# A change to a kernel

A Trainium2 kernel in Tile. Each change is traced through the code before it is run; then its result is given, and at the end why.

## The kernel

This version passes the check below.

~~~python
from contextlib import ExitStack
import concourse.bass as bass
import concourse.tile as tile
from concourse import mybir
from concourse.masks import make_identity
from concourse._compat import with_exitstack
FP = mybir.dt.float32
AF = mybir.ActivationFunctionType
ALU = mybir.AluOpType
P = 128
L = 256
DM = 128
NH = 2
NS = 16
DTR = 8
KC = 4
TB = 512
NSEQ = TB // L
NTT = TB // P
NE = 8
NF = 4
NC = 2
NU = NS // NC * NH
UPE = NU // NE
LAG = 3
EPS = 1e-5
@with_exitstack
def kernel_body(
    ctx: ExitStack,
    tc: tile.TileContext,
    x: bass.AP,
    in_wT: bass.AP,
    conv_w: bass.AP,
    conv_b: bass.AP,
    xp_wT: bass.AP,
    dt_wT: bass.AP,
    dt_b: bass.AP,
    A_log: bass.AP,
    D: bass.AP,
    out_wT: bass.AP,
    g1: bass.AP,
    b1: bass.AP,
    g2: bass.AP,
    b2: bass.AP,
    w1T: bass.AP,
    fb1: bass.AP,
    w2T: bass.AP,
    fb2: bass.AP,
    Wg: bass.AP,
    Wu: bass.AP,
    Wd: bass.AP,
    out: bass.AP,
):
    nc = tc.nc
    NG = x.shape[0] // TB
    xg = x.rearrange("(g c p) d -> g p c d", p=P, c=NTT)
    og = out.rearrange("(g c p) d -> g p c d", p=P, c=NTT)
    const = ctx.enter_context(tc.tile_pool(name="const", bufs=1))
    act = ctx.enter_context(tc.tile_pool(name="act", bufs=2))
    scan = ctx.enter_context(tc.tile_pool(name="scan", bufs=2))
    small = ctx.enter_context(tc.tile_pool(name="small", bufs=4))
    dram = ctx.enter_context(tc.tile_pool(name="dram", bufs=2, space=bass.MemoryType.DRAM))
    ps = ctx.enter_context(tc.tile_pool(name="ps", bufs=5, space=bass.MemoryType.PSUM))
    ps_acc = ctx.enter_context(tc.tile_pool(name="ps_acc", bufs=1, space=bass.MemoryType.PSUM))
    def psum(name):
        return ps.tile([P, TB], FP, tag="ps", name=name)
    def tmp(name):
        return act.tile([P, TB], FP, tag="tmp", bufs=10, name=name)
    def load(name, shape, src):
        t = const.tile(shape, FP, tag=name, name=name)
        nc.scalar.dma_start(out=t, in_=src)
        return t
    def column(name, src, n):
        return load(name, [P, n], src.rearrange("(n p) -> p n", p=P))
    x_tiles = {}
    def load_x(g):
        x_tiles[g] = act.tile([P, NTT, DM], FP, tag="xt", bufs=3, name=f"xt{g}")
        nc.sync.dma_start(out=x_tiles[g], in_=xg[g])
    load_x(0)
    g1_sb = column("g1", g1, 1)
    b1_sb = column("b1", b1, 1)
    inw = load("inw", [P, 2 * NH * P], in_wT)
    cw = load("cw", [P, NH, KC], conv_w.rearrange("(h p) k -> p h k", p=P))
    cb = column("cb", conv_b, NH)
    xpw = load("xpw", [P, NH, DTR + 2 * NS], xp_wT.rearrange("(h p) r -> p h r", p=P))
    dtw = load("dtw", [DTR, NH * P], dt_wT)
    dtb = column("dtb", dt_b, NH)
    A_sb = load("A", [P, NH, NS], A_log.rearrange("(h p) n -> p h n", p=P))
    D_sb = column("D", D, NH)
    outw = load("outw", [P, NH, DM], out_wT.rearrange("(h p) d -> p h d", p=P))
    g2_sb = column("g2", g2, 1)
    b2_sb = column("b2", b2, 1)
    w1 = load("w1", [P, NF * P], w1T)
    fb1_sb = column("fb1", fb1, NF)
    w2 = load("w2", [P, NF, DM], w2T.rearrange("(f p) d -> p f d", p=P))
    fb2_bc = load("fb2", [P, DM], fb2.partition_broadcast(P))
    wg = const.tile([P, NE, NF * P], FP, tag="wg", name="wg")
    wu = const.tile([P, NE, NF * P], FP, tag="wu", name="wu")
    wd = const.tile([P, NE, NF, DM], FP, tag="wd", name="wd")
    def load_expert(e):
        nc.sync.dma_start(out=wg[:, e, :], in_=Wg[e])
        nc.sync.dma_start(out=wu[:, e, :], in_=Wu[e])
        nc.sync.dma_start(out=wd[:, e], in_=Wd[e].rearrange("(f p) d -> p f d", p=P))
    ident = const.tile([P, P], FP, tag="ident", name="ident")
    make_identity(nc, ident)
    mhalf = const.tile([P, NTT], FP, tag="mhalf", name="mhalf")
    nc.gpsimd.memset(mhalf, -0.5)
    nc.scalar.activation(A_sb, A_sb, AF.Exp)
    nc.vector.tensor_scalar(A_sb, A_sb, -1.0, None, ALU.mult)
    nc.vector.tensor_scalar(cw, cw, 0.5, None, ALU.mult)
    nc.vector.tensor_scalar(cb, cb, 0.5, None, ALU.mult)
    def layernorm(src, dst, name):
        st = small.tile([P, NTT, 6], FP, tag="st", name=f"st_{name}")
        mv = small.tile([P, NTT, 2], FP, tag="mv", name=f"mv_{name}")
        for c in range(NTT):
            nc.vector.bn_stats(st[:, c, :], src[:, c, :])
        for c in range(NTT):
            nc.vector.bn_aggr(mv[:, c, :], st[:, c, :])
        ve = small.tile([P, NTT], FP, tag="ve", name=f"ve_{name}")
        nc.vector.tensor_scalar(ve, mv[:, :, 1], EPS, None, ALU.add)
        rs = small.tile([P, NTT], FP, tag="rs", name=f"rs_{name}")
        nc.gpsimd.tensor_tensor(rs, ve, mhalf, ALU.pow)
        for c in range(NTT):
            nc.vector.tensor_scalar(
                dst[:, c, :], src[:, c, :], mv[:, c, 0:1], rs[:, c : c + 1], ALU.subtract, ALU.mult
            )
    def transpose(src, name):
        pt = psum(name)
        for c in range(NTT):
            nc.tensor.transpose(pt[:, bass.ts(c, P)], src[:, c, :], ident)
        return pt
    def as4(t):
        return t.rearrange("p (c d) -> p c d", d=DM)
    state = {}
    def stage_a(g):
        xt = x_tiles[g]
        xh = tmp(f"xh{g}")
        layernorm(xt, as4(xh), f"a{g}")
        pt = transpose(as4(xh), f"pxn{g}")
        xn = tmp(f"xn{g}")
        nc.scalar.activation(xn, pt, AF.Identity, bias=b1_sb[:, 0:1], scale=g1_sb[:, 0:1])
        yield
        xpad = act.tile([P, NH, NSEQ, L + KC - 1], FP, tag="xpad", bufs=1, name=f"xpad{g}")
        nc.gpsimd.memset(xpad[:, :, :, 0 : KC - 1], 0.0)
        xc = act.tile([P, NH, TB], FP, tag="xc", name=f"xc{g}")
        zg = act.tile([P, NH, TB], FP, tag="zg", name=f"zg{g}")
        for h in range(NH):
            pi = psum(f"pi{g}_{h}")
            nc.tensor.matmul(pi, lhsT=inw[:, bass.ts(h, P)], rhs=xn, start=True, stop=True)
            nc.scalar.copy(xpad[:, h, :, KC - 1 :], pi.rearrange("p (b l) -> p b l", b=NSEQ))
            hc = tmp(f"hc{g}_{h}")
            hv = hc.rearrange("p (b l) -> p b l", b=NSEQ)
            nc.vector.tensor_scalar(
                hv, xpad[:, h, :, 0:L], cw[:, h, 0:1], cb[:, h : h + 1], ALU.mult, ALU.add
            )
            for k in range(1, KC):
                nc.vector.scalar_tensor_tensor(
                    hv, xpad[:, h, :, k : k + L], cw[:, h, k : k + 1], hv, ALU.mult, ALU.add
                )
            th = tmp(f"th{g}_{h}")
            nc.scalar.activation(th, hc, AF.Tanh)
            nc.vector.scalar_tensor_tensor(xc[:, h, :], th, 1.0, hc, ALU.add, ALU.mult)
        for h in range(NH):
            pz = psum(f"pz{g}_{h}")
            nc.tensor.matmul(pz, lhsT=inw[:, bass.ts(NH + h, P)], rhs=xn, start=True, stop=True)
            tz = tmp(f"tz{g}_{h}")
            nc.scalar.activation(tz, pz, AF.Tanh, scale=0.5)
            nc.vector.scalar_tensor_tensor(zg[:, h, :], tz, 1.0, pz, ALU.add, ALU.mult)
        yield
        pd = psum(f"pd{g}")
        R = DTR + 2 * NS
        for h in range(NH):
            nc.tensor.matmul(pd[0:R, :], lhsT=xpw[:, h, :], rhs=xc[:, h, :], start=(h == 0), stop=(h == NH - 1))
        dbc = act.tile([R, TB], FP, tag="dbc", bufs=1, name=f"dbc{g}")
        nc.scalar.copy(dbc, pd[0:R, :])
        bc = dram.tile([2 * NS, TB], FP, tag="bc", name=f"bc{g}")
        nc.sync.dma_start(out=bc, in_=dbc[DTR:R, :])
        dt = act.tile([P, NH, TB], FP, tag="dt", name=f"dt{g}")
        u = act.tile([P, NH, TB], FP, tag="u", name=f"u{g}")
        ee = act.tile([P, NH, TB], FP, tag="ee", bufs=1, name=f"ee{g}")
        for h in range(NH):
            pv = psum(f"pv{g}_{h}")
            nc.tensor.matmul(pv, lhsT=dtw[:, bass.ts(h, P)], rhs=dbc[0:DTR, :], start=True, stop=True)
            nc.scalar.activation(ee[:, h, :], pv, AF.Abs, bias=dtb[:, h : h + 1])
            nc.scalar.activation(dt[:, h, :], pv, AF.Relu, bias=dtb[:, h : h + 1])
            nc.scalar.activation(ee[:, h, :], ee[:, h, :], AF.Exp, scale=-1.0)
            ww = tmp(f"ww{g}_{h}")
            nc.vector.tensor_scalar(ww, ee[:, h, :], 1.0, 1.0, ALU.add, ALU.subtract)
            nc.vector.tensor_sub(ww, ee[:, h, :], ww)
            nc.vector.tensor_add(dt[:, h, :], dt[:, h, :], ww)
        nc.scalar.activation(ee, ee, AF.Ln, bias=1.0)
        nc.vector.tensor_add(dt, dt, ee)
        nc.vector.tensor_mul(u, dt, xc)
        state[g] = dict(xc=xc, zg=zg, dt=dt, u=u, bc=bc)
    def unit_front(g, i):
        s = state[g]
        n0, h = (i // NH) * NC, i % NH
        if h == 0:
            for what, r0 in (("B", n0), ("C", NS + n0)):
                t = scan.tile([P, NC, TB], FP, tag=what, name=f"{what}{g}_{i}")
                nc.sync.dma_start(out=t, in_=s["bc"][r0 : r0 + NC, :].partition_broadcast(P))
                s[what, n0] = t
        dA = scan.tile([P, NC, TB], FP, tag="dA", name=f"dA{g}_{i}")
        for j in range(NC):
            nc.scalar.activation(dA[:, j, :], s["dt"][:, h, :], AF.Exp, scale=A_sb[:, h, n0 + j : n0 + j + 1])
        nc.gpsimd.memset(dA.rearrange("p n (b l) -> p (n b) l", l=L)[:, :, 0:1], 0.0)
        dBx = scan.tile([P, NC, TB], FP, tag="dBx", bufs=3, name=f"dBx{g}_{i}")
        nc.gpsimd.tensor_tensor(
            dBx, s["B", n0], s["u"][:, h : h + 1, :].to_broadcast([P, NC, TB]), ALU.mult
        )
        s["dA", i], s["dBx", i] = dA, dBx
    def unit_back(g, i):
        s = state[g]
        n0, h = (i // NH) * NC, i % NH
        dA, dBx = s.pop(("dA", i)), s.pop(("dBx", i))
        if n0 == 0:
            s["y", h] = ps_acc.tile([P, TB], FP, tag=f"y{h}", name=f"y{g}_{h}")
        hs = dBx.rearrange("p n t -> p (n t)")
        nc.vector.tensor_tensor_scan(hs, dA.rearrange("p n t -> p (n t)"), hs, 0.0, ALU.mult, ALU.add)
        nc.vector.tensor_mul(dBx, dBx, s["C", n0])
        for j in range(NC):
            nc.tensor.matmul(
                s["y", h], lhsT=ident, rhs=dBx[:, j, :], start=(n0 + j == 0), stop=(n0 + j == NS - 1)
            )
    def stage_c(g):
        s = state[g]
        xt = x_tiles[g]
        yt = act.tile([P, NH, TB], FP, tag="yt", bufs=1, name=f"yt{g}")
        for h in range(NH):
            nc.vector.scalar_tensor_tensor(
                yt[:, h, :], s["xc"][:, h, :], D_sb[:, h : h + 1], s["y", h], ALU.mult, ALU.add
            )
            nc.gpsimd.tensor_tensor(yt[:, h, :], yt[:, h, :], s["zg"][:, h, :], ALU.mult)
        po = psum(f"po{g}")
        for c in range(NTT):
            for h in range(NH):
                nc.tensor.matmul(
                    po[:, bass.ts(c, P)], lhsT=yt[:, h, bass.ts(c, P)], rhs=outw[:, h, :],
                    start=(h == 0), stop=(h == NH - 1),
                )
        x1 = tmp(f"x1{g}")
        xtf = xt.rearrange("p c d -> p (c d)")
        nc.vector.scalar_tensor_tensor(x1, po, 0.5, xtf, ALU.mult, ALU.add)
        yield
        xh = tmp(f"x1h{g}")
        layernorm(as4(x1), as4(xh), f"b{g}")
        pt = transpose(as4(xh), f"ph{g}")
        h2 = tmp(f"h2{g}")
        nc.scalar.activation(h2, pt, AF.Identity, bias=b2_sb[:, 0:1], scale=g2_sb[:, 0:1])
        res = tmp(f"res{g}")
        nc.gpsimd.tensor_tensor(res, x1, xtf, ALU.add)
        nc.gpsimd.tensor_tensor(
            as4(res), as4(res), fb2_bc[:, :].unsqueeze(1).to_broadcast([P, NTT, DM]), ALU.add
        )
        r = act.tile([P, NF, TB], FP, tag="r", bufs=1, name=f"r{g}")
        for f in range(NF):
            pf = psum(f"pf{g}_{f}")
            nc.tensor.matmul(pf, lhsT=w1[:, bass.ts(f, P)], rhs=h2, start=True, stop=True)
            nc.scalar.activation(r[:, f, :], pf, AF.Relu, bias=fb1_sb[:, f : f + 1])
        yield
        po = psum(f"pff{g}")
        for c in range(NTT):
            for f in range(NF):
                nc.tensor.matmul(
                    po[:, bass.ts(c, P)], lhsT=r[:, f, bass.ts(c, P)], rhs=w2[:, f, :],
                    start=(f == 0), stop=(f == NF - 1),
                )
        nc.vector.tensor_add(res, po, res)
        x2 = act.tile([P, NTT, DM], FP, tag="x2", name=f"x2{g}")
        layernorm(as4(res), x2, f"c{g}")
        pt = transpose(x2, f"px2{g}")
        x2T = act.tile([P, TB], FP, tag="x2T", name=f"x2T{g}")
        nc.scalar.copy(x2T, pt)
        state[g] = dict(x2=x2, x2T=x2T)
    def expert(g, e):
        s = state[g]
        if e == 0:
            s["acc"] = ps_acc.tile([P, TB], FP, tag="acc", name=f"acc{g}")
        hT = [None] * NF
        def up(f):
            pg = psum(f"pg{g}_{e}_{f}")
            nc.tensor.matmul(pg, lhsT=wg[:, e, bass.ts(f, P)], rhs=s["x2T"], start=True, stop=True)
            pu = psum(f"pu{g}_{e}_{f}")
            nc.tensor.matmul(pu, lhsT=wu[:, e, bass.ts(f, P)], rhs=s["x2T"], start=True, stop=True)
            th = act.tile([P, TB], FP, tag="eth", name=f"eth{g}_{e}_{f}")
            nc.scalar.activation(th, pg, AF.Tanh, scale=0.5)
            hT[f] = act.tile([P, TB], FP, tag="hT", bufs=4, name=f"hT{g}_{e}_{f}")
            nc.vector.scalar_tensor_tensor(hT[f], th, 1.0, pg, ALU.add, ALU.mult)
            nc.vector.tensor_mul(hT[f], hT[f], pu)
        def down(f):
            nc.tensor.matmul(
                s["acc"], lhsT=wd[:, e, f, :], rhs=hT[f],
                start=(e == 0 and f == 0), stop=(e == NE - 1 and f == NF - 1),
            )
        up(0)
        for f in range(1, NF):
            up(f)
            down(f - 1)
        down(NF - 1)
    def stage_e(g):
        s = state.pop(g)
        ao = tmp(f"ao{g}")
        nc.scalar.mul(ao, s["acc"], 0.5)
        pt = transpose(as4(ao), f"pao{g}")
        y = tmp(f"fin{g}")
        nc.vector.tensor_add(y, pt, s["x2"].rearrange("p c d -> p (c d)"))
        ot = act.tile([P, NTT, DM], FP, tag="ot", name=f"ot{g}")
        layernorm(as4(y), ot, f"e{g}")
        nc.sync.dma_start(out=og[g], in_=ot)
    for _ in stage_a(0):
        pass
    unit_front(0, 0)
    ahead = iter(())
    behind = iter(())
    for slot in range((NG + 1) * NE + LAG):
        g, i = divmod(slot, NE)
        if g < NG:
            if i == 0:
                behind = stage_c(g - 1) if g > 0 else iter(())
            if i == LAG:
                ahead = stage_a(g + 1) if g + 1 < NG else iter(())
            if i == LAG - 1 and g + 1 < NG:
                load_x(g + 1)
        elif i == 0 and g == NG:
            behind = stage_c(g - 1)
        for k in range(i * UPE, (i + 1) * UPE):
            if g < NG:
                if k + 1 < NU:
                    unit_front(g, k + 1)
                elif g + 1 < NG:
                    for _ in ahead:
                        pass
                    unit_front(g + 1, 0)
                unit_back(g, k)
        if slot < NE:
            load_expert(slot)
        next(behind, None)
        next(ahead, None)
        m, e = divmod(slot - NE - LAG, NE)
        if 0 <= m < NG:
            expert(m, e)
            if e == NE - 1:
                stage_e(m)
def kernel(**inputs):
    import numpy as _np
    import concourse.bacc as _bacc
    import concourse.tile as _tile
    from concourse import mybir as _mybir
    from concourse.bass_utils import run_bass_kernel_spmd as _run
    a = {k: _np.asarray(v) for k, v in inputs.items()}
    B, S, H = a["L0_attn_x"].shape
    arrays = {
        "x": a["L0_attn_x"].reshape(B * S, H),
        "in_wT": a["L0_attn_in_proj_w"].T,
        "conv_w": a["L0_attn_conv_w"][:, 0, :],
        "conv_b": a["L0_attn_conv_b"],
        "xp_wT": a["L0_attn_x_proj_w"].T,
        "dt_wT": a["L0_attn_dt_proj_w"].T,
        "dt_b": a["L0_attn_dt_proj_b"],
        "A_log": a["L0_attn_A_log"],
        "D": a["L0_attn_D"],
        "out_wT": a["L0_attn_out_proj_w"].T,
        "g1": a["L0_attn_ln1_g"],
        "b1": a["L0_attn_ln1_b"],
        "g2": a["L0_attn_ln2_g"],
        "b2": a["L0_attn_ln2_b"],
        "w1T": a["L0_attn_ffn_w1"].T,
        "fb1": a["L0_attn_ffn_b1"],
        "w2T": a["L0_attn_ffn_w2"].T,
        "fb2": a["L0_attn_ffn_b2"],
        "Wg": a["L0_ffn_Wg"],
        "Wu": a["L0_ffn_Wu"],
        "Wd": a["L0_ffn_Wd"],
    }
    arrays = {f"in_{k}_dram": _np.ascontiguousarray(v) for k, v in arrays.items()}
    nc = _bacc.Bacc("TRN2", target_bir_lowering=False, num_devices=1)
    args = [
        nc.dram_tensor(k, v.shape, _mybir.dt.from_np(v.dtype), kind="ExternalInput").ap()
        for k, v in arrays.items()
    ]
    args.append(nc.dram_tensor("out_0_dram", (B * S, H), FP, kind="ExternalOutput").ap())
    with _tile.TileContext(nc) as tc:
        kernel_body(tc, *args)
    r = _run(nc, [arrays], core_ids=[0])
    return _np.asarray(r.results[0]["out_0_dram"]).reshape(B, S, H)
~~~

## The check

Each version is built for the chip and then run in the instruction-level simulator with its race detector on. The run must end, and the outputs must be finite and agree with the reference within bounds. A version can fail by a data race, a semaphore race, a deadlock, NaN or inf, wrong values, a read of memory that it has not written, or a refusal by the build. The simulator fills memory that was never written with NaN and refuses most reads of bytes that still belong to an earlier tile. Tile gives a tile its slot at its first write; tiles of one tag take their slots in the order in which the code first writes them, while other ready work may be reordered; a deadlock over slots is found when the kernel is built. The race detector takes semaphore waits and drains, with what follows from them, as order. Queue order serves between TensorE's matmuls and transposes, except in the row-tile case below; on another engine it does not order a compute instruction's write after an earlier compute instruction's read, whatever the distance. It also counts as data races, when nothing orders them, two engines on one PSUM bank and 32-partition quadrant, reads included; two matmuls from different row tiles of one tiling mode into one bank and quadrant; and two Pool instructions in which different Q7 cores both read or both write the same 16 partitions, the cores being counted from each operand's start partition. A wait on an engine's compute instruction covers its earlier compute instructions. Most reads of SBUF or PSUM bytes last written under another tensor's name are refused, padding included.

## Change 1, to the kernel above

~~~diff
--- before.py
+++ after.py
@@ -20,10 +20,16 @@
 NE = 8
 NF = 4
 NC = 2
-NU = NS // NC * NH
-UPE = NU // NE
-LAG = 3
+NK = NH * NS
+NJ = NE * NF
+AHEAD = 2
+LAG_Y = 2
+LAG_D = 2
+FETCH = 4
+START_A = 15
 EPS = 1e-5
+FAR = 3e38
+SLOW = 1e-30
 @with_exitstack
 def kernel_body(
     ctx: ExitStack,
@@ -57,15 +63,14 @@
     og = out.rearrange("(g c p) d -> g p c d", p=P, c=NTT)
     const = ctx.enter_context(tc.tile_pool(name="const", bufs=1))
     act = ctx.enter_context(tc.tile_pool(name="act", bufs=2))
-    scan = ctx.enter_context(tc.tile_pool(name="scan", bufs=2))
+    scan = ctx.enter_context(tc.tile_pool(name="scan", bufs=3))
     small = ctx.enter_context(tc.tile_pool(name="small", bufs=4))
     dram = ctx.enter_context(tc.tile_pool(name="dram", bufs=2, space=bass.MemoryType.DRAM))
-    ps = ctx.enter_context(tc.tile_pool(name="ps", bufs=5, space=bass.MemoryType.PSUM))
-    ps_acc = ctx.enter_context(tc.tile_pool(name="ps_acc", bufs=1, space=bass.MemoryType.PSUM))
-    def psum(name):
-        return ps.tile([P, TB], FP, tag="ps", name=name)
-    def tmp(name):
-        return act.tile([P, TB], FP, tag="tmp", bufs=10, name=name)
+    ps = ctx.enter_context(tc.tile_pool(name="ps", bufs=1, space=bass.MemoryType.PSUM))
+    def bank(tag, name, bufs=1):
+        return ps.tile([P, TB], FP, tag=tag, bufs=bufs, name=name)
+    def wide(tag, name, bufs):
+        return act.tile([P, TB], FP, tag=tag, bufs=bufs, name=name)
     def load(name, shape, src):
         t = const.tile(shape, FP, tag=name, name=name)
         nc.scalar.dma_start(out=t, in_=src)
@@ -76,6 +81,7 @@
     def load_x(g):
         x_tiles[g] = act.tile([P, NTT, DM], FP, tag="xt", bufs=3, name=f"xt{g}")
         nc.sync.dma_start(out=x_tiles[g], in_=xg[g])
+    ctx.enter_context(tc.manual_schedule())
     load_x(0)
     g1_sb = column("g1", g1, 1)
     b1_sb = column("b1", b1, 1)
@@ -106,10 +112,12 @@
     mhalf = const.tile([P, NTT], FP, tag="mhalf", name="mhalf")
     nc.gpsimd.memset(mhalf, -0.5)
     nc.scalar.activation(A_sb, A_sb, AF.Exp)
-    nc.vector.tensor_scalar(A_sb, A_sb, -1.0, None, ALU.mult)
+    nc.vector.tensor_scalar(A_sb, A_sb, SLOW, -1.0, ALU.max, ALU.mult)
     nc.vector.tensor_scalar(cw, cw, 0.5, None, ALU.mult)
     nc.vector.tensor_scalar(cb, cb, 0.5, None, ALU.mult)
-    def layernorm(src, dst, name):
+    def as4(t):
+        return t.rearrange("p (c d) -> p c d", d=DM)
+    def norm_stats(src, name):
         st = small.tile([P, NTT, 6], FP, tag="st", name=f"st_{name}")
         mv = small.tile([P, NTT, 2], FP, tag="mv", name=f"mv_{name}")
         for c in range(NTT):
@@ -120,227 +128,389 @@
         nc.vector.tensor_scalar(ve, mv[:, :, 1], EPS, None, ALU.add)
         rs = small.tile([P, NTT], FP, tag="rs", name=f"rs_{name}")
         nc.gpsimd.tensor_tensor(rs, ve, mhalf, ALU.pow)
-        for c in range(NTT):
-            nc.vector.tensor_scalar(
-                dst[:, c, :], src[:, c, :], mv[:, c, 0:1], rs[:, c : c + 1], ALU.subtract, ALU.mult
+        return mv, rs
+    def norm_shift(stats, name):
+        mv, rs = stats
+        nb = small.tile([P, NTT], FP, tag="nb", name=f"nb_{name}")
+        nc.vector.scalar_tensor_tensor(nb, mv[:, :, 0], -1.0, rs, ALU.mult, ALU.mult)
+        return rs, nb
+    def norm_apply(src, dst, scale):
+        rs, nb = scale
+        for c in range(NTT):
+            nc.scalar.activation(
+                dst[:, c, :], src[:, c, :], AF.Identity, bias=nb[:, c : c + 1], scale=rs[:, c : c + 1]
             )
     def transpose(src, name):
-        pt = psum(name)
+        pt = bank("pm", name)
         for c in range(NTT):
             nc.tensor.transpose(pt[:, bass.ts(c, P)], src[:, c, :], ident)
         return pt
-    def as4(t):
-        return t.rearrange("p (c d) -> p c d", d=DM)
     state = {}
+    taken = []
+    def take():
+        while taken:
+            yield
+            yield
+        taken.append(True)
     def stage_a(g):
         xt = x_tiles[g]
-        xh = tmp(f"xh{g}")
-        layernorm(xt, as4(xh), f"a{g}")
+        s = state[g] = {}
+        yield
+        stats = norm_stats(xt, f"a{g}")
+        yield
+        yield
+        scale = norm_shift(stats, f"a{g}")
+        yield
+        xh = wide("xh", f"xh{g}", 2)
+        norm_apply(xt, as4(xh), scale)
+        yield
+        yield from take()
         pt = transpose(as4(xh), f"pxn{g}")
-        xn = tmp(f"xn{g}")
+        yield
+        xn = wide("xn", f"xn{g}", 1)
         nc.scalar.activation(xn, pt, AF.Identity, bias=b1_sb[:, 0:1], scale=g1_sb[:, 0:1])
-        yield
-        xpad = act.tile([P, NH, NSEQ, L + KC - 1], FP, tag="xpad", bufs=1, name=f"xpad{g}")
-        nc.gpsimd.memset(xpad[:, :, :, 0 : KC - 1], 0.0)
-        xc = act.tile([P, NH, TB], FP, tag="xc", name=f"xc{g}")
-        zg = act.tile([P, NH, TB], FP, tag="zg", name=f"zg{g}")
+        taken.clear()
+        yield
+        xc = s["xc"] = act.tile([P, NH, TB], FP, tag="xc", name=f"xc{g}")
+        yield from take()
+        pi = bank("pm", f"pi{g}_0")
+        nc.tensor.matmul(pi, lhsT=inw[:, 0:P], rhs=xn, start=True, stop=True)
+        yield
         for h in range(NH):
-            pi = psum(f"pi{g}_{h}")
-            nc.tensor.matmul(pi, lhsT=inw[:, bass.ts(h, P)], rhs=xn, start=True, stop=True)
-            nc.scalar.copy(xpad[:, h, :, KC - 1 :], pi.rearrange("p (b l) -> p b l", b=NSEQ))
-            hc = tmp(f"hc{g}_{h}")
+            hc = wide("hc", f"hc{g}_{h}", 1)
+            nc.scalar.activation(
+                hc, pi, AF.Identity, bias=cb[:, h : h + 1], scale=cw[:, h, KC - 1 : KC]
+            )
+            yield
             hv = hc.rearrange("p (b l) -> p b l", b=NSEQ)
-            nc.vector.tensor_scalar(
-                hv, xpad[:, h, :, 0:L], cw[:, h, 0:1], cb[:, h : h + 1], ALU.mult, ALU.add
-            )
+            pv = pi.rearrange("p (b l) -> p b l", b=NSEQ)
             for k in range(1, KC):
                 nc.vector.scalar_tensor_tensor(
-                    hv, xpad[:, h, :, k : k + L], cw[:, h, k : k + 1], hv, ALU.mult, ALU.add
+                    hv[:, :, k:], pv[:, :, : L - k], cw[:, h, KC - 1 - k : KC - k], hv[:, :, k:],
+                    ALU.mult, ALU.add,
                 )
-            th = tmp(f"th{g}_{h}")
-            nc.scalar.activation(th, hc, AF.Tanh)
-            nc.vector.scalar_tensor_tensor(xc[:, h, :], th, 1.0, hc, ALU.add, ALU.mult)
-        for h in range(NH):
-            pz = psum(f"pz{g}_{h}")
-            nc.tensor.matmul(pz, lhsT=inw[:, bass.ts(NH + h, P)], rhs=xn, start=True, stop=True)
-            tz = tmp(f"tz{g}_{h}")
-            nc.scalar.activation(tz, pz, AF.Tanh, scale=0.5)
-            nc.vector.scalar_tensor_tensor(zg[:, h, :], tz, 1.0, pz, ALU.add, ALU.mult)
-        yield
-        pd = psum(f"pd{g}")
+            yield
+            nc.scalar.activation(pi, hc, AF.Tanh)
+            yield
+            nc.vector.scalar_tensor_tensor(xc[:, h, :], pi, 1.0, hc, ALU.add, ALU.mult)
+            taken.clear()
+            if h == 0:
+                yield from take()
+                pi = bank("pm", f"pi{g}_1")
+                nc.tensor.matmul(pi, lhsT=inw[:, P : 2 * P], rhs=xn, start=True, stop=True)
+                yield
         R = DTR + 2 * NS
+        yield from take()
+        pd = bank("pm", f"pd{g}")
         for h in range(NH):
             nc.tensor.matmul(pd[0:R, :], lhsT=xpw[:, h, :], rhs=xc[:, h, :], start=(h == 0), stop=(h == NH - 1))
+        yield
         dbc = act.tile([R, TB], FP, tag="dbc", bufs=1, name=f"dbc{g}")
         nc.scalar.copy(dbc, pd[0:R, :])
-        bc = dram.tile([2 * NS, TB], FP, tag="bc", name=f"bc{g}")
-        nc.sync.dma_start(out=bc, in_=dbc[DTR:R, :])
-        dt = act.tile([P, NH, TB], FP, tag="dt", name=f"dt{g}")
-        u = act.tile([P, NH, TB], FP, tag="u", name=f"u{g}")
-        ee = act.tile([P, NH, TB], FP, tag="ee", bufs=1, name=f"ee{g}")
+        taken.clear()
+        bc = s["bc"] = dram.tile([2 * NS, TB], FP, tag="bc", name=f"bc{g}")
+        nc.scalar.dma_start(out=bc, in_=dbc[DTR:R, :])
+        yield
+        dt = s["dt"] = act.tile([P, NH, TB], FP, tag="dt", name=f"dt{g}")
+        u = s["u"] = act.tile([P, NH, TB], FP, tag="u", name=f"u{g}")
         for h in range(NH):
-            pv = psum(f"pv{g}_{h}")
+            yield from take()
+            pv = bank("pm", f"pv{g}_{h}")
             nc.tensor.matmul(pv, lhsT=dtw[:, bass.ts(h, P)], rhs=dbc[0:DTR, :], start=True, stop=True)
-            nc.scalar.activation(ee[:, h, :], pv, AF.Abs, bias=dtb[:, h : h + 1])
-            nc.scalar.activation(dt[:, h, :], pv, AF.Relu, bias=dtb[:, h : h + 1])
-            nc.scalar.activation(ee[:, h, :], ee[:, h, :], AF.Exp, scale=-1.0)
-            ww = tmp(f"ww{g}_{h}")
-            nc.vector.tensor_scalar(ww, ee[:, h, :], 1.0, 1.0, ALU.add, ALU.subtract)
-            nc.vector.tensor_sub(ww, ee[:, h, :], ww)
-            nc.vector.tensor_add(dt[:, h, :], dt[:, h, :], ww)
-        nc.scalar.activation(ee, ee, AF.Ln, bias=1.0)
-        nc.vector.tensor_add(dt, dt, ee)
-        nc.vector.tensor_mul(u, dt, xc)
-        state[g] = dict(xc=xc, zg=zg, dt=dt, u=u, bc=bc)
-    def unit_front(g, i):
-        s = state[g]
-        n0, h = (i // NH) * NC, i % NH
+            yield
+            nc.scalar.activation(dt[:, h, :], pv, AF.Identity, bias=dtb[:, h : h + 1])
+            taken.clear()
+            if h == 0:
+                yield
+        nc.scalar.activation(dt, dt, AF.Softplus)
+        yield
+        for h in range(NH):
+            nc.gpsimd.tensor_tensor(u[:, h, :], dt[:, h, :], xc[:, h, :], ALU.mult)
+        nc.gpsimd.memset(dt.rearrange("p h (b l) -> p (h b) l", l=L)[:, :, 0:1], FAR)
+        s["ready"] = True
+        zg = s["zg"] = act.tile([P, NH, TB], FP, tag="zg", name=f"zg{g}")
+        for h in range(NH):
+            yield from take()
+            pz = bank("pm", f"pz{g}_{h}")
+            for c in range(NTT):
+                nc.tensor.matmul(
+                    pz[:, bass.ts(c, P)], lhsT=xn[:, bass.ts(c, P)], rhs=inw[:, bass.ts(NH + h, P)],
+                    start=True, stop=True,
+                )
+            yield
+            tz = wide("tz", f"tz{g}_{h}", 1)
+            nc.scalar.activation(tz, pz, AF.Tanh, scale=0.5)
+            yield
+            nc.vector.scalar_tensor_tensor(zg[:, h, :], tz, 1.0, pz, ALU.add, ALU.mult)
+            taken.clear()
+        yield
+    def fetch(g, k):
+        s = state[g]
+        n0 = k % NS
+        for what, r0 in (("B", n0), ("C", NS + n0)):
+            t = scan.tile([P, NC, TB], FP, tag=what, bufs=3, name=f"{what}{g}_{k}")
+            nc.sync.dma_start(out=t, in_=s["bc"][r0 : r0 + NC, :].partition_broadcast(P))
+            s[what, k // NC] = t
+    def front(g, k):
+        s = state[g]
+        h, n = divmod(k, NS)
+        dA = bank("dA", f"dA{g}_{k}", 2)
+        nc.scalar.activation(dA, s["dt"][:, h, :], AF.Exp, scale=A_sb[:, h, n : n + 1])
+        dBx = scan.tile([P, TB], FP, tag="dBx", bufs=4, name=f"dBx{g}_{k}")
+        nc.gpsimd.tensor_tensor(dBx, s["B", k // NC][:, k % NC, :], s["u"][:, h, :], ALU.mult)
+        s["front", k] = dA, dBx
+    def back(g, k):
+        s = state[g]
+        dA, dBx = s.pop(("front", k))
+        nc.vector.tensor_tensor_scan(dA, dA, dBx, 0.0, ALU.mult, ALU.add)
+        hC = scan.tile([P, TB], FP, tag="hC", bufs=4, name=f"hC{g}_{k}")
+        nc.vector.tensor_mul(hC, dA, s["C", k // NC][:, k % NC, :])
+        s["hC", k] = hC
+    def add_transposed(y, src, first, last):
+        for c in range(NTT):
+            nc.tensor.matmul(
+                y[:, bass.ts(c, P)], lhsT=src[:, bass.ts(c, P)], rhs=ident, is_transpose=True,
+                start=first and c == 0, stop=last and c == NTT - 1, skip_group_check=True,
+            )
+    def skip(g, h):
+        s = state[g]
+        t = s["skip", h] = wide("skip", f"skip{g}_{h}", 1)
+        nc.scalar.activation(t, s["xc"][:, h, :], AF.Copy, scale=D_sb[:, h : h + 1])
+    def sum_states(g, k):
+        s = state[g]
+        h, n = divmod(k, NS)
+        if n == 0:
+            s["y", h] = bank("y", f"y{g}_{h}")
+            add_transposed(s["y", h], s.pop(("skip", h)), True, False)
+        add_transposed(s["y", h], s.pop(("hC", k)), False, n == NS - 1)
+    def gate(g, h):
+        s = state[g]
+        yz = s["yz", h] = wide("yz", f"yz{g}_{h}", 2)
+        nc.vector.tensor_mul(yz, s.pop(("y", h)), s["zg"][:, h, :])
+    def stage_y(g, h):
+        s = state[g]
+        yield
+        yield from take()
+        pt = transpose(as4(s.pop(("yz", h))), f"pyt{g}_{h}")
+        yield
         if h == 0:
-            for what, r0 in (("B", n0), ("C", NS + n0)):
-                t = scan.tile([P, NC, TB], FP, tag=what, name=f"{what}{g}_{i}")
-                nc.sync.dma_start(out=t, in_=s["bc"][r0 : r0 + NC, :].partition_broadcast(P))
-                s[what, n0] = t
-        dA = scan.tile([P, NC, TB], FP, tag="dA", name=f"dA{g}_{i}")
-        for j in range(NC):
-            nc.scalar.activation(dA[:, j, :], s["dt"][:, h, :], AF.Exp, scale=A_sb[:, h, n0 + j : n0 + j + 1])
-        nc.gpsimd.memset(dA.rearrange("p n (b l) -> p (n b) l", l=L)[:, :, 0:1], 0.0)
-        dBx = scan.tile([P, NC, TB], FP, tag="dBx", bufs=3, name=f"dBx{g}_{i}")
-        nc.gpsimd.tensor_tensor(
-            dBx, s["B", n0], s["u"][:, h : h + 1, :].to_broadcast([P, NC, TB]), ALU.mult
-        )
-        s["dA", i], s["dBx", i] = dA, dBx
-    def unit_back(g, i):
-        s = state[g]
-        n0, h = (i // NH) * NC, i % NH
-        dA, dBx = s.pop(("dA", i)), s.pop(("dBx", i))
-        if n0 == 0:
-            s["y", h] = ps_acc.tile([P, TB], FP, tag=f"y{h}", name=f"y{g}_{h}")
-        hs = dBx.rearrange("p n t -> p (n t)")
-        nc.vector.tensor_tensor_scan(hs, dA.rearrange("p n t -> p (n t)"), hs, 0.0, ALU.mult, ALU.add)
-        nc.vector.tensor_mul(dBx, dBx, s["C", n0])
-        for j in range(NC):
-            nc.tensor.matmul(
-                s["y", h], lhsT=ident, rhs=dBx[:, j, :], start=(n0 + j == 0), stop=(n0 + j == NS - 1)
-            )
+            s["yt"] = act.tile([P, NH, TB], FP, tag="yt", bufs=1, name=f"yt{g}")
+        nc.scalar.copy(s["yt"][:, h, :], pt)
+        taken.clear()
+        yield
     def stage_c(g):
         s = state[g]
         xt = x_tiles[g]
-        yt = act.tile([P, NH, TB], FP, tag="yt", bufs=1, name=f"yt{g}")
-        for h in range(NH):
-            nc.vector.scalar_tensor_tensor(
-                yt[:, h, :], s["xc"][:, h, :], D_sb[:, h : h + 1], s["y", h], ALU.mult, ALU.add
-            )
-            nc.gpsimd.tensor_tensor(yt[:, h, :], yt[:, h, :], s["zg"][:, h, :], ALU.mult)
-        po = psum(f"po{g}")
+        xtf = xt.rearrange("p c d -> p (c d)")
+        yield from stage_y(g, 1)
+        yield from take()
+        po = bank("pm", f"po{g}")
         for c in range(NTT):
             for h in range(NH):
                 nc.tensor.matmul(
-                    po[:, bass.ts(c, P)], lhsT=yt[:, h, bass.ts(c, P)], rhs=outw[:, h, :],
+                    po[:, bass.ts(c, P)], lhsT=s["yt"][:, h, bass.ts(c, P)], rhs=outw[:, h, :],
                     start=(h == 0), stop=(h == NH - 1),
                 )
-        x1 = tmp(f"x1{g}")
-        xtf = xt.rearrange("p c d -> p (c d)")
+        yield
+        yield
+        x1 = wide("x1", f"x1{g}", 1)
         nc.vector.scalar_tensor_tensor(x1, po, 0.5, xtf, ALU.mult, ALU.add)
-        yield
-        xh = tmp(f"x1h{g}")
-        layernorm(as4(x1), as4(xh), f"b{g}")
-        pt = transpose(as4(xh), f"ph{g}")
-        h2 = tmp(f"h2{g}")
-        nc.scalar.activation(h2, pt, AF.Identity, bias=b2_sb[:, 0:1], scale=g2_sb[:, 0:1])
-        res = tmp(f"res{g}")
+        taken.clear()
+        stats = norm_stats(as4(x1), f"b{g}")
+        res = wide("res", f"res{g}", 1)
         nc.gpsimd.tensor_tensor(res, x1, xtf, ALU.add)
+        yield
+        yield
+        scale = norm_shift(stats, f"b{g}")
         nc.gpsimd.tensor_tensor(
             as4(res), as4(res), fb2_bc[:, :].unsqueeze(1).to_broadcast([P, NTT, DM]), ALU.add
         )
+        yield
+        xh = wide("xh", f"x1h{g}", 2)
+        norm_apply(as4(x1), as4(xh), scale)
+        yield
+        yield from take()
+        pt = transpose(as4(xh), f"ph{g}")
+        yield
+        h2 = wide("h2", f"h2{g}", 1)
+        nc.scalar.activation(h2, pt, AF.Identity, bias=b2_sb[:, 0:1], scale=g2_sb[:, 0:1])
+        taken.clear()
+        yield
         r = act.tile([P, NF, TB], FP, tag="r", bufs=1, name=f"r{g}")
         for f in range(NF):
-            pf = psum(f"pf{g}_{f}")
+            yield from take()
+            pf = bank("pm", f"pf{g}_{f}")
             nc.tensor.matmul(pf, lhsT=w1[:, bass.ts(f, P)], rhs=h2, start=True, stop=True)
+            yield
             nc.scalar.activation(r[:, f, :], pf, AF.Relu, bias=fb1_sb[:, f : f + 1])
-        yield
-        po = psum(f"pff{g}")
+            taken.clear()
+            yield
+        yield from take()
+        po = bank("pm", f"pff{g}")
         for c in range(NTT):
             for f in range(NF):
                 nc.tensor.matmul(
                     po[:, bass.ts(c, P)], lhsT=r[:, f, bass.ts(c, P)], rhs=w2[:, f, :],
                     start=(f == 0), stop=(f == NF - 1),
                 )
+            if c % 2 == 1:
+                yield
+                yield
         nc.vector.tensor_add(res, po, res)
+        taken.clear()
+        stats = norm_stats(as4(res), f"c{g}")
+        yield
+        yield
+        scale = norm_shift(stats, f"c{g}")
+        yield
         x2 = act.tile([P, NTT, DM], FP, tag="x2", name=f"x2{g}")
-        layernorm(as4(res), x2, f"c{g}")
+        norm_apply(as4(res), x2, scale)
+        yield
+        yield from take()
         pt = transpose(x2, f"px2{g}")
-        x2T = act.tile([P, TB], FP, tag="x2T", name=f"x2T{g}")
+        yield
+        x2T = wide("x2T", f"x2T{g}", 2)
         nc.scalar.copy(x2T, pt)
+        taken.clear()
         state[g] = dict(x2=x2, x2T=x2T)
-    def expert(g, e):
-        s = state[g]
-        if e == 0:
-            s["acc"] = ps_acc.tile([P, TB], FP, tag="acc", name=f"acc{g}")
-        hT = [None] * NF
-        def up(f):
-            pg = psum(f"pg{g}_{e}_{f}")
-            nc.tensor.matmul(pg, lhsT=wg[:, e, bass.ts(f, P)], rhs=s["x2T"], start=True, stop=True)
-            pu = psum(f"pu{g}_{e}_{f}")
-            nc.tensor.matmul(pu, lhsT=wu[:, e, bass.ts(f, P)], rhs=s["x2T"], start=True, stop=True)
-            th = act.tile([P, TB], FP, tag="eth", name=f"eth{g}_{e}_{f}")
-            nc.scalar.activation(th, pg, AF.Tanh, scale=0.5)
-            hT[f] = act.tile([P, TB], FP, tag="hT", bufs=4, name=f"hT{g}_{e}_{f}")
-            nc.vector.scalar_tensor_tensor(hT[f], th, 1.0, pg, ALU.add, ALU.mult)
-            nc.vector.tensor_mul(hT[f], hT[f], pu)
-        def down(f):
-            nc.tensor.matmul(
-                s["acc"], lhsT=wd[:, e, f, :], rhs=hT[f],
-                start=(e == 0 and f == 0), stop=(e == NE - 1 and f == NF - 1),
-            )
-        up(0)
-        for f in range(1, NF):
-            up(f)
-            down(f - 1)
-        down(NF - 1)
+        yield
+    def up(g, j):
+        s = state[g]
+        e, f = divmod(j, NF)
+        pg = bank("pe", f"pg{g}_{j}", 3)
+        nc.tensor.matmul(pg, lhsT=wg[:, e, bass.ts(f, P)], rhs=s["x2T"], start=True, stop=True)
+        pu = bank("pe", f"pu{g}_{j}", 3)
+        nc.tensor.matmul(pu, lhsT=wu[:, e, bass.ts(f, P)], rhs=s["x2T"], start=True, stop=True)
+        th = wide("eth", f"eth{g}_{j}", 2)
+        nc.scalar.activation(th, pg, AF.Tanh, scale=0.5)
+        us = wide("us", f"us{g}_{j}", 3)
+        nc.scalar.copy(us, pu)
+        s["up", j] = pg, th, us
+    def half_gate(g, j):
+        s = state[g]
+        pg, th, us = s.pop(("up", j))
+        v = wide("v", f"v{g}_{j}", 3)
+        nc.vector.scalar_tensor_tensor(v, th, 1.0, pg, ALU.add, ALU.mult)
+        s["v", j] = v, us
+    def hidden(g, j):
+        s = state[g]
+        v, us = s.pop(("v", j))
+        nc.gpsimd.tensor_tensor(v, v, us, ALU.mult)
+        s["h", j] = v
+    def down(g, j):
+        s = state[g]
+        e, f = divmod(j, NF)
+        if j == 0:
+            s["acc"] = bank("acc", f"acc{g}")
+        nc.tensor.matmul(
+            s["acc"], lhsT=wd[:, e, f, :], rhs=s.pop(("h", j)), start=(j == 0), stop=(j == NJ - 1)
+        )
     def stage_e(g):
         s = state.pop(g)
-        ao = tmp(f"ao{g}")
+        ao = wide("ao", f"ao{g}", 1)
         nc.scalar.mul(ao, s["acc"], 0.5)
+        yield
+        yield from take()
         pt = transpose(as4(ao), f"pao{g}")
-        y = tmp(f"fin{g}")
+        yield
+        yield
+        y = wide("fin", f"fin{g}", 1)
         nc.vector.tensor_add(y, pt, s["x2"].rearrange("p c d -> p (c d)"))
+        taken.clear()
+        stats = norm_stats(as4(y), f"e{g}")
+        yield
+        yield
+        scale = norm_shift(stats, f"e{g}")
+        yield
         ot = act.tile([P, NTT, DM], FP, tag="ot", name=f"ot{g}")
-        layernorm(as4(y), ot, f"e{g}")
-        nc.sync.dma_start(out=og[g], in_=ot)
-    for _ in stage_a(0):
-        pass
-    unit_front(0, 0)
-    ahead = iter(())
-    behind = iter(())
-    for slot in range((NG + 1) * NE + LAG):
-        g, i = divmod(slot, NE)
-        if g < NG:
-            if i == 0:
-                behind = stage_c(g - 1) if g > 0 else iter(())
-            if i == LAG:
-                ahead = stage_a(g + 1) if g + 1 < NG else iter(())
-            if i == LAG - 1 and g + 1 < NG:
+        norm_apply(as4(y), ot, scale)
+        nc.scalar.dma_start(out=og[g], in_=ot)
+        yield
+    scans = [(g, k) for g in range(NG) for k in range(NK)]
+    todo = []
+    running = []
+    n_exp = 0
+    def start(stage):
+        running.append(stage)
+    def half():
+        for r in list(running):
+            if next(r, running) is running:
+                running.remove(r)
+    start(stage_a(0))
+    while running and "ready" not in state.get(0, {}):
+        half()
+        half()
+    for e in range(NE):
+        load_expert(e)
+    load_x(1)
+    for k in range(0, FETCH, NC):
+        fetch(0, k)
+    for h in range(1):
+        skip(0, 0)
+    for k in range(AHEAD):
+        front(0, k)
+    t = 0
+    experts_of = None
+    j = 0
+    finished = 0
+    waiting = []
+    pending_y = {}
+    while finished < NG or running:
+        in_scan = t < len(scans)
+        if in_scan:
+            g, k = scans[t]
+            if k == 0 and 0 < g and g + 1 < NG:
                 load_x(g + 1)
-        elif i == 0 and g == NG:
-            behind = stage_c(g - 1)
-        for k in range(i * UPE, (i + 1) * UPE):
-            if g < NG:
-                if k + 1 < NU:
-                    unit_front(g, k + 1)
-                elif g + 1 < NG:
-                    for _ in ahead:
-                        pass
-                    unit_front(g + 1, 0)
-                unit_back(g, k)
-        if slot < NE:
-            load_expert(slot)
-        next(behind, None)
-        next(ahead, None)
-        m, e = divmod(slot - NE - LAG, NE)
-        if 0 <= m < NG:
-            expert(m, e)
-            if e == NE - 1:
-                stage_e(m)
+            if k == START_A and g + 1 < NG:
+                start(stage_a(g + 1))
+            t2 = t + FETCH
+            if t2 < len(scans) and t2 % NC == 0:
+                if "bc" not in state.get(scans[t2][0], {}):
+                    raise ValueError("B and C are fetched before they are made")
+                fetch(*scans[t2])
+        half()
+        if experts_of is None and waiting:
+            experts_of, j = waiting.pop(0), 0
+        m = experts_of
+        if m is not None and j < NJ:
+            up(m, j)
+        b = t - LAG_Y - 1
+        if 0 <= b < len(scans) and scans[b][1] % NS == NS - 1:
+            gb, kb = scans[b]
+            gate(gb, kb // NS)
+            start_now = stage_y(gb, 0) if kb // NS == 0 else stage_c(gb)
+            start(start_now)
+            next(start_now)
+        b = t - LAG_Y
+        if 0 <= b < len(scans):
+            sum_states(*scans[b])
+        if m is not None and 0 <= j - 1 < NJ:
+            hidden(m, j - 1)
+        if in_scan:
+            back(g, k)
+            t2 = t + AHEAD
+            if t2 < len(scans):
+                g2_, k2_ = scans[t2]
+                front(g2_, k2_)
+                if k2_ % NS == NS - 1 and t2 + 1 < len(scans):
+                    g3, k3 = scans[t2 + 1]
+                    skip(g3, k3 // NS)
+        if m is not None and j < NJ:
+            half_gate(m, j)
+        if m is not None and 0 <= j - LAG_D < NJ:
+            down(m, j - LAG_D)
+        half()
+        if m is not None:
+            j += 1
+            if j - LAG_D >= NJ:
+                start(stage_e(m))
+                experts_of = None
+                finished += 1
+        for q in range(NG):
+            if "x2T" in state.get(q, {}) and not state[q].get("queued"):
+                state[q]["queued"] = True
+                waiting.append(q)
+        t += 1
 def kernel(**inputs):
     import numpy as _np
     import concourse.bacc as _bacc
~~~

### Trace

1. Hunks in order.
- Constants: NK=32, NJ=32, AHEAD=2, LAG_Y=2, LAG_D=2, FETCH=4, START_A=15, FAR, SLOW.
- Pools: one PSUM pool with tags pm, dA, y, pe, acc; `wide` takes its tag from the caller.
- `tc.manual_schedule()` entered.
- A_sb clamped away from zero.
- Layernorm split; the apply moves to ScalarE; `take()` is a trace-time lock on pm.
- stage_a: conv read from PSUM, Softplus, FAR memset into dt, zg token-major.
- fetch, front, back: dA in PSUM, scan in place.
- skip, sum_states, gate, stage_y: y built from accumulating transposes.
- stage_c, experts, stage_e cut into steps; new driver loop.

2. PSUM banks: pm 1 + dA 2 + y 1 + pe 3 + acc 1 = 8 banks of 2 KiB, which fits exactly.

3. SBUF per partition, in KiB. const: wg, wu, wd 48; inw 2, dtw 1, outw 1, w1 2, w2 2, fb2 0.5, ident 0.5, the rest about 1: 58. act: xt 6, xc, dt, u, zg 8 each = 32, dbc 2, yt 4, r 8, x2 4, ot 4: 60. wide: xh 2, xn, hc, tz, skip, yz 2, x1, res, h2, x2T 2, eth 2, us 3, v 3, ao, fin = 23 slots, 46. scan: B 12, C 12, dBx 8, hC 8: 40. small under 1. Total about 205 against about 208, so in bytes: const 49152+2048+1024+1024+2048+2048+512+512 = 58368, plus cw 32, xpw 320, A 128, nine small tiles at 32 = 288, giving 59136. act 61440, wide 47104, scan 40960, small 4×(96+32+32+32+32) = 896. Sum 209536 against about 212,800; about 3,300 bytes spare.

4. Prologue. Each `half()` advances stage_a(0) by one yield. Yields: 1 start; 2, 3 stats; 4 shift; 5 xh; 6 transpose; 7 xn; 8 pi0; 9, 10, 11 hc, taps, tanh; 12 xc0 and pi1; 13, 14, 15; 16 xc1 and pd; 17 dbc and bc; 18 pv0; 19 dt0; 20 pv1; 21 dt1 and Softplus; 22 u, FAR memset, `ready`, pz0. So `bc` is set at advance 17 and `ready` at advance 22. The prologue loop ends after 22 halves.

5. Does `raise ValueError("B and C are fetched before they are made")` fire? stage_a(1) starts at t=15 and gets two advances per step. `fetch(1,0)` comes at t=28, before that step's first half. Steps 15 to 27 give 26 advances; 17 are needed. Only stage_y(0,0) competes for pm. It starts at t=18, after advance 7: first half of t=18 is advance 7 (clear); `next(start_now)` passes the first yield. In the second half, stage_a takes pm for pi0 (8), and stage_y blocks. At t=19: 9, 10; t=20: 11, then 12, which clears and retakes pm in the same advance. t=21: 13, 14; t=22: 15, 16 (clear, retake for pd); t=23 first half: 17, `bc` set. The fetch check at t=28 is met.

6. Are dt and u ready for `front(1,0)` at t=30? stage_y blocked in the second half of t=18 and rechecks every two advances, so always in second halves. At t=23 second half stage_a runs first, takes pm for pv0 (18). t=24: 19 clears, 20 retakes. t=25: 21 clears; 22 sets u, FAR and `ready`, takes pz0. So u is written by t=25. t=26: tz, then zg0, clear, retake pz1. t=27: tz, then zg1 and clear; stage_y follows in that half, takes pm and transposes yz(0,0). yt[0] is copied at t=28, ahead of stage_c(0) at t=34. `skip(1,0)` at t=29 finds xc.

7. Later groups have stage_c(g-1) alive. stage_c(0) starts at t=34. Advances needed uncontended: stage_y part: 1, 2 transpose, 3 copy; 4, 5 po; 6, 7 x1; 8 shift; 9 xh; 10; 11 h2; 12 to 19 for pf; 20 to 23 pff; 24, 25 res; 26; 27 x2; 28 transpose; 29 x2T. At t=34 it gets 2 (the `next` and the second half), so after t=46 it has 26. At t=47, when stage_a(2) starts: 27, 28; t=48: 29. stage_a(2) first wants pm at its advance 6, t=49 second half. stage_e(m): experts of group 0 start at t=49 and end after j=33, at t=82; stage_e(0) starts at t=83, inside stage_a(3) (from t=79, if NG>3). It blocks at t=83 second half and is starved like stage_y until zg ends, so stage_a keeps its timing.

8. Does expert timing drift and stall slots? Experts take 34 steps per group against 32 for the scan; group 1 starts at t=83, group 2 at t=117. x2T(1) is written at about t=80; x2 and x2T have 2 slots. x2(2) is written near t=111, needing x2(0), read by stage_e(0) near t=92. The lag grows 2 per group: stage_e(m) starts at 83+34m, x2(m+2) is written at 111+32m, so trouble needs m above about 9. NG is not printed. `acc`, one bank: `down(1,0)` at t=85 follows `nc.scalar.mul(ao, acc)` at t=83.

9. Slot order in the scan. y: gate(k=15) at t=18 is traced before `sum_states` k=16 at the same t, which opens the next y. dA, 2 banks: front(k+2) follows back(k). B, C, 3 slots: fetch of pair p+2 at t=2p takes the slot of pair p-1, last read at front(2p-1) for B and at back(2p-1) for C. hC, 4 slots, read 2 steps later. skip, 1 slot: skip(0,1) at t=13; skip(0,0) was consumed at t=2. Each wait points backwards in trace order.

10. pe, 3 banks. up(j) writes pg_j, pu_j; pg_j needs at the latest the release of pu_{j-2}, pu_j at the latest that of pg_{j-1}, read by half_gate(j-1) the step before. v, 3 slots: v_j reuses v_{j-3}, read by down at the prior step. us_j reuses us_{j-3}, read by hidden earlier. All released by earlier instructions.

11. Operands. Scan: in0 dA in PSUM, dBx in SBUF, one PSUM input. Conv tap: pv PSUM, hv SBUF; `hv[:, :, k:]` with `pv[:, :, :L-k]` times cw[3-k] equals the padded form. GpSimd touches only SBUF; u, dBx and hidden use full 128-partition operands, so each core keeps its 16 partitions. `AF.Copy` with a pointer scale and `AF.Softplus` are new; the Trainium skill does not say whether either is refused.

12. Values. FAR × A ≤ -3e8 or overflows: A_sb reaches -16 if A_log is log(1..16), and 3e38×-16 exceeds fp32 inside the affine, giving -inf, then exp gives 0. The Trainium skill, "ScalarE: Activation LUTs", states that exp maps -Inf after the affine to 0; the stored dA is 0. u is computed before the memset, ordered by Tile's tracking.

13. y accumulation. The skip transposes: `start` only at c==0 clears the bank's bits, c=1..3 overwrite. The Trainium skill, "PSUM — Partial Sum Buffer", says narrow transposes never accumulate, while an fp32 transpose sets its bits, so the later fp32 ones add. y block c is [token, channel]; zg block c is xn_c^T·inw, also [token, channel]; the transpose returns channel-major yt. The 0.5 in x1 closes the z gate.

14. Weighing. No slot cycle, unwritten read or layout error was found. The riskiest access is the accumulating transpose into y, closed by `start=first and c == 0` with fp32 data. Residual risks: build refusal of Softplus or Copy with scale, the transient -inf, the narrow SBUF margin. The forecast is a pass.

Verdict before the run: it passes the check (chance of passing: 57 in 100).

### Result

The version produced NaN or inf.

~~~text
NonfiniteError: dt.float32@dt0_178_set:[[1024, 128], [1, 512]]_scaled_and_biased has 256 nonfinite elements, 0.390625%
~~~

## Trying a fix

Step 12 computed this overflow but let the -inf stand. The message names dt0: 256 elements are 128 partitions times NSEQ=2 sequence starts, the columns holding FAR. At 3e38 any |A| above about 1.13 overflows. FAR must stay finite when scaled, yet reach exp's zero at SLOW.

~~~diff
--- before.py
+++ after.py
@@ -29,5 +29,5 @@
 START_A = 15
 EPS = 1e-5
-FAR = 3e38
+FAR = 1e33
 SLOW = 1e-30
 @with_exitstack
~~~

At 1e33 the scaled value is at most -1000 even at the clamp SLOW=1e-30, so fp32 exp still gives 0 and the scan restarts at each sequence. It stays finite for |A| up to about 3.4e5; step 12's -16 gives -1.6e34. No tile or order changes. What remains is a later fault hidden so far, most likely in the accumulating fp32 transposes into y or in late slot timing. Chance of passing: 80 in 100.

The patched version produced NaN or inf.

~~~text
NonfiniteError: dt.float32@dt0_178_set:[[1024, 128], [1, 512]]_scaled_and_biased has 256 nonfinite elements, 0.390625%
~~~

### A second try, on top of the first

The first try fell short: message and count are unchanged. With FAR=1e33 the product would need |A| above 3.4e5. The [1, 512] read of dt0 is front's Exp input for h=0; its 256 elements are likely again 128 partitions times the two start columns that only nc.gpsimd.memset(dt..., FAR) marks. How a value there turns nonfinite is not shown. Common to both runs is a sentinel in dt sent through the scale. The scan needs only dA equal to 0 at each start. The old kernel stored that zero directly; GpSimd cannot do so now that dA is in PSUM, but VectorE can. Placed in back, the memset follows Exp and precedes the scan, and serves both halves h. The sentinel then has to go.

~~~diff
--- before.py
+++ after.py
@@ -29,5 +29,4 @@
 START_A = 15
 EPS = 1e-5
-FAR = 1e33
 SLOW = 1e-30
 @with_exitstack
@@ -227,5 +226,4 @@
         for h in range(NH):
             nc.gpsimd.tensor_tensor(u[:, h, :], dt[:, h, :], xc[:, h, :], ALU.mult)
-        nc.gpsimd.memset(dt.rearrange("p h (b l) -> p (h b) l", l=L)[:, :, 0:1], FAR)
         s["ready"] = True
         zg = s["zg"] = act.tile([P, NH, TB], FP, tag="zg", name=f"zg{g}")
@@ -263,4 +261,5 @@
         s = state[g]
         dA, dBx = s.pop(("front", k))
+        nc.vector.memset(dA.rearrange("p (b l) -> p b l", l=L)[:, :, 0:1], 0.0)
         nc.vector.tensor_tensor_scan(dA, dA, dBx, 0.0, ALU.mult, ALU.add)
         hC = scan.tile([P, TB], FP, tag="hC", bufs=4, name=f"hC{g}_{k}")
~~~

Exp now reads only Softplus values, and the two start columns of each dA bank become 0 whatever A is, so the scan restarts as in the old kernel. The write is fp32 by VectorE to a live dA tile, ordered by Tile after ScalarE's Exp and before the scan; no space is added. The accumulating fp32 transposes into y, and later slot timing, remain unproved and are the main risk. Chance of passing: 76 in 100.

The patched version passed the check.

The run confirms that storing the zero in `dA` ends the refusal (no run on a chip) and that no later fault was hidden. It does not show why 1e33 failed. The patch cures: no sentinel enters the Exp. It gives up the one memset of `dt` per group for 32 VectorE memsets, ahead of the scans. The memset could stand in `front` too, after the Exp; that was not run. `SLOW` has lost its purpose and stays, untested alone.

## Why change 1 failed

The sentinel in `dt`, once scaled, is what the simulator refuses. The second run carried 1e33, and a product with that passes 3.4e38 only if |A| exceeds about 3.4e5 in every partition. A_log is not printed. So A is that large: the message counts nonfinite elements.

What the runs bear out is the rule that decides: the message tests the scaled intermediate, whatever Exp then makes of it. Before the change, the Exp read ordinary `dt` values and the zero was written into `dA` afterwards, and that intermediate passed the test. Removing the sentinel ends the refusal.

The Trainium skill, "ScalarE: Activation LUTs", states that an Exp input of -Inf after the affine gives 0. On a chip `dA` would be the intended 0 (not run), so only the checker objects.

The trace in hindsight. Step 12 reached the right line and found the risk in the affine. It closed with "the stored dA is 0", which takes only stored tensors to be tested. The skill page it cited describes the chip's result, not what the simulator accepts. The check lists "NaN or inf" as a failure without limiting it to outputs. Step 14 ranked the event as a residual risk, "the transient -inf", and forecast a pass.

The first try took the fp32 maximum as the bound to clear, and its run showed that a margin of about 20,000 times at |A| = 16 is no proof when A_log is not printed.

The bank count, the 209536-byte total and the advance counts hold on recount. Softplus, Copy with a scale and the SBUF margin were not faults: the patched version keeps them unchanged and passes.

To carry over. When a change plants a large sentinel so that an activation saturates, check the value after the affine at the largest scale, not only the stored result: the simulator can refuse that intermediate even where the function maps it to a finite value. If the scale's range is not known, write the wanted value into the output after the activation.
